# A change to a kernel

A Trainium2 kernel in Tile for eight cores. Each change is traced through the code before it is run; then its result is given, and at the end why.

## The inputs

From the reference program:

~~~python
kernel_name = 'mk_audio_tower_d1_tok_audfeat2048_r4_aa2db9'
~~~

The reference program's inputs, by name, type and shape, before any split over the cores:

~~~text
x: bfloat16 [64, 750, 1]
L0_tok_W: bfloat16 [512, 128]
L0_tok_b: bfloat16 [512]
L0_attn_Wq: bfloat16 [512, 512]
L0_attn_Wk: bfloat16 [512, 512]
L0_attn_Wv: bfloat16 [512, 512]
L0_attn_Wo: bfloat16 [512, 512]
L0_ffn_w_gate_up: bfloat16 [4096, 512]
L0_ffn_w_down: bfloat16 [512, 2048]
~~~

## The kernel

This version passes the check below.

~~~python
import math
import ml_dtypes
import numpy as np
import concourse.bass as bass
from concourse import mybir
from concourse.libnrt import get_dma_mask_from_physical, logical_to_physical_core_id
BF = mybir.dt.bfloat16
F32 = mybir.dt.float32
ACTF = mybir.ActivationFunctionType
ALU = mybir.AluOpType
AX = mybir.AxisListType
ET = mybir.EngineType
NB, NT, D, H, DH = 8, 10, 512, 16, 32
TOK = NB * NT
SR = 104
def input_shard_spec():
    return {
        "x": (("core_a", "core_b", "hbm"), None, None),
        "L0_ffn_w_down": (None, ("core_b", "hbm")),
    }
class Cols:
    def __init__(self):
        self.n, self.parts = 0, []
    def add(self, a):
        full = np.zeros((128, a.shape[1]), np.float32)
        full[: a.shape[0]] = a
        self.parts.append(full)
        s = slice(self.n, self.n + a.shape[1])
        self.n += a.shape[1]
        return s
    def data(self):
        return np.concatenate(self.parts, 1)
def _tables():
    inv = 1.0 / 10000.0 ** (np.arange(0, DH, 2, dtype=np.float64) / DH)
    ang = np.arange(NT, dtype=np.float64)[:, None] * inv[None, :]
    cos = np.concatenate([np.cos(ang), np.cos(ang)], 1).T
    sin = np.concatenate([np.sin(ang), -np.sin(ang)], 1).T
    sc = 1.0 / math.sqrt(DH)
    row_h = np.full(128, -1)
    row_q = np.zeros(128, int)
    for hh in range(2):
        for h in range(4):
            for q in range(NT):
                row_h[hh * 64 + h * NT + q] = hh * 4 + h
                row_q[hh * 64 + h * NT + q] = q
    k = np.arange(NT)
    f, b, s = Cols(), Cols(), Cols()
    C = {}
    C["ropeq"] = f.add(np.tile(np.concatenate([cos, sin], 1) * sc, (4, 1)))
    C["ropek"] = f.add(np.tile(np.concatenate([cos, sin], 1), (4, 1)))
    C["nband"] = b.add(np.where(np.abs(row_q[:SR, None] - k[None, :]) <= 1, 0.0, -1e30))
    C["same"] = b.add(((row_h[:SR, None] == row_h[None, :SR]) & (row_h[:SR, None] >= 0)).astype(float))
    C["tieb"] = s.add(np.tile(-4e-6 * k, NB)[None, :])
    sel = np.zeros((NT, SR))
    for p in range(SR):
        if row_h[p] >= 0:
            sel[row_q[p], p] = 1.0
    C["sel"] = s.add(sel)
    caus = np.where(k[None, :] <= np.arange(NT)[:, None], 0.0, -1e30)
    C["caus"] = s.add(np.tile(caus, (1, NB)))
    bm = np.zeros((TOK, TOK))
    for p in range(TOK):
        bm[p, p // NT * NT : p // NT * NT + NT] = 1.0
    C["bmask"] = b.add(bm)
    return C, f.data(), b.data()[:SR], s.data()[:NT]
def kernel(tc, ins, outs):
    with (
        tc.sbuf_pool(name="sb", bufs=1) as sb,
        tc.psum_pool(name="ps", bufs=1) as ps,
        tc.manual_schedule(engines={ET.PE, ET.Activation, ET.DVE, ET.Pool, ET.SP}),
    ):
        _body(tc, ins, outs, sb, ps)
def _body(tc, ins, outs, sb, ps):
    nc = tc.nc
    G = [list(range(8))]
    QN = 4
    NI = 2048 // QN // 128
    NP = QN - 1
    SH = TOK // 2
    C, fnp, bnp, snp = _tables()
    ftab_d = nc.inline_tensor(fnp, name="ftab")
    stab_d = nc.inline_tensor(snp.astype(ml_dtypes.bfloat16), name="stab")
    btab_d = nc.inline_tensor(bnp.astype(ml_dtypes.bfloat16), name="btab")
    pat = sb.tile([TOK, 128], BF, name="pat")
    xa = ins["x"][:, :, :]
    zeros = sb.tile([128, 512], BF, name="zeros")
    nc.vector.memset(zeros[:], 0.0)
    bcol = sb.tile([128, 4], BF, name="bcol")
    nc.scalar.dma_start(out=bcol[:], in_=ins["L0_tok_b"][:].rearrange("(c p) -> p c", p=128))
    nc.gpsimd.dma_start(out=pat[:], in_=bass.AP(xa.tensor, 0, [[750, NB], [64, NT], [1, 128]]))
    identt = sb.tile([128, 128], BF, name="identt")
    nc.gpsimd.memset(identt[:], 0.0)
    nc.gpsimd.affine_select(
        out=identt[:], in_=identt[:], compare_op=ALU.not_equal, fill=1.0, base=0, pattern=[[-1, 128]], channel_multiplier=1
    )
    ident = identt[:]
    ftab = sb.tile([128, fnp.shape[1]], F32, name="ftab_s")
    nc.gpsimd.dma_start(out=ftab[:], in_=ftab_d[:, :])
    def load_T(name, src):
        rows, cols = src.shape
        t = sb.tile([128, cols // 128, rows], BF, name=name)
        nc.sync.dma_start_transpose(out=t[:], in_=src)
        return t
    def load(name, src):
        t = sb.tile([128, src.shape[0] // 128, src.shape[1]], BF, name=name)
        nc.scalar.dma_start(out=t[:], in_=src.rearrange("(r p) i -> p r i", p=128))
        return t
    wtok = load_T("wtok", ins["L0_tok_W"][:, :])
    wq1n = load("wq1n", ins["L0_attn_Wq"][256:512, :])
    wq = [load_T("wq0", ins["L0_attn_Wq"][0:256, :]), sb.tile([128, 4, 256], BF, name="wq1")]
    wk = [load_T(f"wk{a}", ins["L0_attn_Wk"][a * 256 : a * 256 + 256, :]) for a in range(2)]
    won = sb.tile([128, 4, D], BF, name="won")
    for r in range(2):
        nc.sync.dma_start(
            out=won[:, 2 * r : 2 * r + 2],
            in_=ins["L0_attn_Wo"][256 * r : 256 * r + 256, :].rearrange("(r p) i -> p r i", p=128),
        )
    wv = load_T("wv", ins["L0_attn_Wv"][:, :])
    wgu = ins["L0_ffn_w_gate_up"]
    wg = sb.tile([128, 4, NI * 128], BF, name="wg")
    wu = sb.tile([128, 4, NI * 128], BF, name="wu")
    wdn = sb.tile([128, 4, NI * 128], BF, name="wdn")
    wdr = ins["L0_ffn_w_down"][:, :].rearrange("(r p) i -> p r i", p=128)
    def load_wd(hf):
        nc.sync.dma_start(out=wdn[:, 2 * hf : 2 * hf + 2], in_=wdr[:, 2 * hf : 2 * hf + 2])
    for arm in tc.SwitchCoreId([ET.SP], n=256):
        g0 = arm.logical % QN * (NI * 128)
        load_wd(0)
        load_wd(1)
        nc.sync.dma_start_transpose(out=wg[:], in_=wgu[g0 : g0 + NI * 128, :])
        nc.sync.dma_start_transpose(out=wu[:], in_=wgu[2048 + g0 : 2048 + g0 + NI * 128, :])
    ones = sb.tile([128, 128], BF, name="ones")
    nc.vector.memset(ones[:], 1.0)
    eps = sb.tile([128, 1], F32, name="eps")
    nc.vector.memset(eps[:], 1e-5)
    tiny = sb.tile([1, 2], F32, name="tiny")
    nc.vector.memset(tiny[:], 0.0)
    nc.scalar.preload_act_table_set("natural_log_exp_and_others")
    negd = sb.tile([128, 1], BF, name="negd")
    nc.vector.memset(negd[:], -1.0 / D)
    qb = [sb.tile([128, 2, NB, 4, NT], BF, name=f"qb{a}") for a in range(2)]
    every = sb.tile([SH, 2, 2, 8, 256], BF, name="every")
    for a in range(2):
        nc.gpsimd.memset(qb[a][:], 0.0)
    stab = sb.tile([NT, snp.shape[1]], BF, name="stab_s")
    nc.gpsimd.dma_start(out=stab[:], in_=stab_d[:, :])
    btab = sb.tile([SR, bnp.shape[1]], BF, name="btab_s")
    bmask = btab[0:TOK, C["bmask"]]
    nband = btab[0:SR, C["nband"]]
    tieb = stab[0:1, C["tieb"]]
    xp = sb.tile([128, NP, 4, TOK], BF, name="xp")
    rsp = sb.tile([128, NP, TOK], F32, name="rsp")
    yp = sb.tile([NP * SH, 2, 2, 256], BF, name="yp")
    sel3 = sb.tile([NP * SH, SH], BF, name="sel3")
    nc.gpsimd.tensor_tensor(sel3[:], ident[0 : NP * SH, 0:SH], ident[0 : NP * SH, SH : 2 * SH], ALU.add)
    nc.gpsimd.tensor_tensor(sel3[:], sel3[:], ident[0 : NP * SH, 2 * SH : 3 * SH], ALU.add)
    nc.gpsimd.dma_start(out=btab[:], in_=btab_d[:, :])
    def acc4(name):
        return ps.tile([128, 2, 2, TOK], F32, name=name, tag="mm", bufs=4)
    r0 = ps.tile([TOK, D], F32, name="r0", tag="r", bufs=1)
    def warm(n, cols=320):
        for _ in range(n):
            nc.tensor.matmul(r0[:, 0:cols], lhsT=zeros[:, 0:TOK], rhs=zeros[:, 0:cols], start=True, stop=True)
    wqt = [ps.tile([128, 2, 256], BF, name=f"wqt{i}", tag="mm", bufs=4) for i in range(2)]
    qa, ka = [acc4("q0"), acc4("q1")], [acc4("k0"), acc4("k1")]
    warm(9)
    pt_ps = ps.tile([128, TOK], BF, name="pt_ps", tag="sm", bufs=2)
    nc.tensor.transpose(pt_ps[:], pat[:], ident[0:TOK, 0:TOK])
    warm(1)
    ws = [sb.tile([128, 1], F32, name=f"ws{i}") for i in range(2)]
    wjunk = sb.tile([128, 256], BF, name="wjunk")
    nc.scalar.activation(wjunk[:], wtok[:, 0, 0:256], ACTF.Copy, accum_out=ws[0][:])
    nc.vector.tensor_reduce(out=ws[1][:], in_=wtok[:, 0, 256:512], axis=AX.X, op=ALU.add)
    pT = sb.tile([128, TOK], BF, name="pT")
    nc.scalar.copy(pT[:], pt_ps[:])
    wneg = sb.tile([128, 128], BF, name="wneg")
    nc.vector.scalar_tensor_tensor(
        wneg[:], ws[0][:].broadcast_to([128, 128]), ws[1][:], negd[:].broadcast_to([128, 128]), ALU.add, ALU.mult
    )
    bs_ps = ps.tile([128, 4], F32, name="bs_ps", tag="sm", bufs=2)
    nc.tensor.matmul(bs_ps[:], lhsT=ones[:], rhs=bcol[:], start=True, stop=True)
    bs = sb.tile([128, 1], F32, name="bs")
    nc.vector.tensor_reduce(out=bs[:], in_=bs_ps[:], axis=AX.X, op=ALU.add)
    bcc = sb.tile([128, 4], F32, name="bcc")
    nc.vector.scalar_tensor_tensor(bcc[:], bs[:].broadcast_to([128, 4]), -1.0 / D, bcol[:], ALU.mult, ALU.add)
    def token_T(accs, stop):
        for m in range(4):
            nc.tensor.matmul(
                accs[m // 2][:, m % 2, :],
                lhsT=wtok[:, 0, m * 128 : (m + 1) * 128],
                rhs=pT[:],
                start=(m % 2 == 0),
                stop=False,
                skip_group_check=True,
            )
        for acc in accs:
            nc.tensor.matmul(
                acc[:],
                lhsT=wneg[:],
                rhs=pT[:].unsqueeze(1).broadcast_to([128, 2, TOK]),
                start=False,
                stop=stop,
                skip_group_check=True,
            )
    def rstd(sq, name):
        ss = ps.tile([128, TOK], F32, name=name + "_ss", tag="sm", bufs=2)
        for c in range(4):
            nc.tensor.matmul(ss[:], lhsT=ones[:], rhs=sq[:, c, :], start=(c == 0), stop=(c == 3))
        lv = sb.tile([128, TOK], F32, name=name + "_lv")
        nc.scalar.activation(lv[:], ss[:], ACTF.Ln, scale=1.0 / D, bias=eps[:])
        rs = sb.tile([128, TOK], F32, name=name + "_rs")
        nc.scalar.activation(rs[:], lv[:], ACTF.Exp, scale=-0.5)
        return rs, lv
    hT = [ps.tile([128, 2, TOK], F32, name=f"hT{i}", tag=("h", "sm")[i], bufs=(1, 2)[i]) for i in range(2)]
    token_T(hT, True)
    sq1 = sb.tile([128, 4, TOK], BF, name="sq1")
    xT = sb.tile([128, 4, TOK], BF, name="xT")
    vcopy, scopy = nc.vector.tensor_copy, nc.scalar.copy
    for i in range(2):
        s_ = slice(2 * i, 2 * i + 2)
        nc.vector.tensor_tensor(
            xT[:, s_], hT[i][:], bcc[:, s_].unsqueeze(2).broadcast_to([128, 2, TOK]), ALU.add
        )
    nc.scalar.activation(sq1[:, 0:2], xT[:, 0:2], ACTF.Square)
    nc.vector.tensor_tensor(sq1[:, 2:4], xT[:, 2:4], xT[:, 2:4], ALU.mult)
    for i in range(2):
        for c in range(2):
            for r in range(2):
                n = 2 * i + c
                nc.tensor.transpose(
                    wqt[i][:, c, r * 128 : (r + 1) * 128], wq1n[:, r, n * 128 : (n + 1) * 128], ident
                )
    scopy(wq[1][:, 0:2], wqt[0][:])
    rs1, _ = rstd(sq1, "l1")
    perm = sb.tile([128, 128], BF, name="perm")
    for h in range(2):
        nc.gpsimd.tensor_copy(
            perm[:].rearrange("p (h t d) -> p h t d", t=2, d=16)[:, :, h, :],
            ident.rearrange("p (h t d) -> p h t d", t=2, d=16)[:, :, 1 - h, :],
        )
    def proj(acc, w):
        for m in range(2):
            for c in range(4):
                nc.tensor.matmul(
                    acc[:, 0, m, :], lhsT=w[:, c, m * 128 : m * 128 + 128], rhs=xT[:, c, :], start=(c == 0), stop=(c == 3)
                )
    def rope_tab(eng, tab):
        t = sb.tile([128, 2, NB, NT], F32, name=tab + "_t")
        eng.tensor_tensor(
            t[:],
            ftab[:, C[tab]].rearrange("p (i q) -> p i q", i=2).unsqueeze(2).broadcast_to([128, 2, NB, NT]),
            rs1[:].rearrange("p (b q) -> p b q", b=NB).unsqueeze(1).broadcast_to([128, 2, NB, NT]),
            ALU.mult,
        )
        return t[:].rearrange("p i b q -> p i (b q)").unsqueeze(2).broadcast_to([128, 2, 2, TOK])
    def rope_mul(src, tb, name, eng=nc.vector):
        t = sb.tile([128, 2, 2, TOK], BF, name=name)
        eng.tensor_tensor(t[:], src.unsqueeze(1).broadcast_to([128, 2, 2, TOK]), tb, ALU.mult)
        return t
    def rope_add(acc, t, ps_=slice(0, 128)):
        for i, l_ in enumerate((ident, perm[:])):
            nc.tensor.matmul(acc, lhsT=l_[:, ps_], rhs=t[:, i], start=(i == 0), stop=(i == 1))
    def spread(a, src, copy, gs_):
        for g in gs_:
            gs = slice(32 * g, 32 * g + 32)
            copy(
                qb[a][gs].rearrange("p m b h q -> p (m b) h q")[:, :, g, :],
                src[gs].rearrange("p m (b q) -> p (m b) q", q=NT),
            )
    kT = [sb.tile([128, 2, NB, NT], BF, name=f"kT{a}") for a in range(2)]
    def keys(a, copy):
        copy(kT[a][:].rearrange("p m b q -> p m (b q)"), ka[a][:, 1])
    proj(qa[0], wq[0])
    vcopy(wq[1][:, 2:4], wqt[1][:])
    ropeq = rope_tab(nc.vector, "ropeq")
    ropek = rope_tab(nc.vector, "ropek")
    t0 = rope_mul(qa[0][:, 0], ropeq, "qt0")
    proj(qa[1], wq[1])
    q1s = sb.tile([128, 2, TOK], F32, name="q1s")
    scopy(q1s[:], qa[1][:, 0])
    t1 = rope_mul(q1s[:], ropeq, "qt1", nc.gpsimd)
    proj(ka[0], wk[0])
    proj(ka[1], wk[1])
    rope_add(qa[0][:, 1], t0)
    spread(0, qa[0][:, 1], scopy, range(4))
    t = rope_mul(ka[0][:, 0], ropek, "kt0")
    q1b = ps.tile([128, 2, TOK], F32, name="q1b", tag="h", bufs=1)
    rope_add(ka[0][:, 1], t)
    rope_add(qa[1][0:96, 1], t1, slice(0, 96))
    rope_add(q1b[96:128], t1, slice(96, 128))
    t = rope_mul(ka[1][:, 0], ropek, "kt1")
    keys(0, vcopy)
    spread(1, qa[1][:, 1], scopy, (0, 1, 2))
    spread(1, q1b[:], vcopy, (3,))
    rc1 = sb.tile([TOK, 1], F32, name="rc1")
    nc.scalar.dma_start(out=rc1[:], in_=rs1[0:1, :])
    sel = stab[0:NT, C["sel"]]
    caus = stab[0:NT, C["caus"]]
    bd = sb.tile([128, 4, 128], BF, name="bd")
    bneg = sb.tile([1, 1], F32, name="bneg")
    nc.gpsimd.tensor_scalar(bneg[:], bs[0:1, :], -1.0 / D, None, ALU.mult)
    same = sb.tile([SR, SR], F32, name="same")
    nc.gpsimd.tensor_copy(same[:], btab[0:SR, C["same"]])
    nc.gpsimd.tensor_tensor(
        bd[:],
        ident.unsqueeze(1).broadcast_to([128, 4, 128]),
        bcc[:].unsqueeze(2).broadcast_to([128, 4, 128]),
        ALU.mult,
    )
    scs = [ps.tile([SR, NB, NT], F32, name=f"sc{a}", tag="sm", bufs=2) for a in range(2)]
    for a in range(2):
        nc.tensor.matmul(
            scs[a][:].rearrange("p b k -> p (b k)"), lhsT=sel, rhs=caus, start=True, stop=False, skip_group_check=True
        )
    rope_add(ka[1][:, 1], t)
    keys(1, vcopy)
    def scores(a):
        for m in range(2):
            for b in range(NB):
                nc.tensor.matmul(
                    scs[a][m * 64 : m * 64 + 40, b, :],
                    lhsT=qb[a][:, m, b].rearrange("p h q -> p (h q)"),
                    rhs=kT[a][:, m, b, :],
                    start=False,
                    stop=(m == 1 and b == NB - 1),
                    skip_group_check=True,
                )
    scores(0)
    woc = sb.tile([128, 4, D], BF, name="woc")
    wt = []
    wmp = ps.tile([128, 4], F32, name="wmp", tag="h", bufs=1)
    def wo_turn(c, rs_=range(4)):
        if rs_[0] == 0:
            wt.append(ps.tile([128, D], BF, name=f"wt{c}", tag="mm", bufs=4))
        for r in rs_:
            nc.tensor.transpose(wt[c][:, r * 128 : (r + 1) * 128], won[:, r, c * 128 : (c + 1) * 128], ident)
    wo_turn(0, (0, 1))
    scores(1)
    wo_turn(0, (2, 3))
    wo_turn(1)
    for c in range(4):
        for r in range(4):
            nc.tensor.matmul(
                wmp[:, c : c + 1], lhsT=won[:, r, c * 128 : (c + 1) * 128], rhs=negd[:], start=(r == 0), stop=(r == 3)
            )
    wo_turn(2)
    def bc8(t):
        return t[:].unsqueeze(2).broadcast_to([SR, NB, NT])
    def two(shape, name, dt=F32):
        return [sb.tile(shape, dt, name=f"{name}{a}") for a in range(2)]
    SM, FU = [SR, NB], [SR, NB, NT]
    def softmax_a(src, name, after, edt=F32, mid=None):
        mx, sh, e = two(SM, name + "m"), two(FU, name + "s"), two(FU, name + "e", edt)
        for a in range(2):
            nc.vector.tensor_reduce(out=mx[a][:], in_=src[a][:], axis=AX.X, op=ALU.max)
            if mid and not a:
                mid()
            nc.vector.tensor_tensor(sh[a][:], src[a][:], bc8(mx[a]), ALU.subtract)
            nc.scalar.activation(e[a][:], sh[a][:], ACTF.Exp)
            after(a, sh[a])
        return sh, e
    def softmax_b(e, name, odt, after, mid=None):
        dn, rc, p = two(SM, name + "d"), two(SM, name + "r"), two(FU, name + "p", odt)
        def total(a):
            nc.vector.tensor_reduce(out=dn[a][:], in_=e[a][:], axis=AX.X, op=ALU.add)
        def inverse(a):
            nc.vector.reciprocal(rc[a][:], dn[a][:])
        def scale(a):
            nc.vector.tensor_tensor(p[a][:], e[a][:], bc8(rc[a]), ALU.mult)
            after(a, p[a])
        total(0)
        if mid:
            mid()
        inverse(0)
        total(1)
        scale(0)
        inverse(1)
        scale(1)
        return p
    s2 = two(FU, "s2")
    def band(a, sh):
        nc.gpsimd.tensor_tensor(s2[a][:], sh[:], nband.unsqueeze(1).broadcast_to(FU), ALU.add)
    s1, e1 = softmax_a(scs, "a", band)
    nc.gpsimd.remote_dma_hostgen_rebase()
    v = sb.tile([TOK, D], BF, name="v")
    v_ps = ps.tile([TOK, D], F32, name="v_ps", tag="r", bufs=1)
    def values(cs):
        for c in cs:
            nc.tensor.matmul(v_ps[:], lhsT=xT[:, c, :], rhs=wv[:, c, :], start=(c == 0), stop=(c == 3))
    def col_sum(a, p):
        tsf = tss[a][:].rearrange("p b k -> p (b k)")
        nc.tensor.matmul(tsf, lhsT=same[:], rhs=p[:].rearrange("p b k -> p (b k)"), start=False, stop=True)
        values(((), (1, 2, 3))[a])
    tss = [ps.tile(FU, F32, name=f"ts{a}", tag="sm", bufs=2) for a in range(2)]
    for a in range(2):
        nc.tensor.matmul(
            tss[a][:].rearrange("p b k -> p (b k)"), lhsT=ones[0:1, 0:SR], rhs=tieb, start=True, stop=False
        )
    values((0,))
    p1 = softmax_b(e1, "a", F32, col_sum)
    wo_turn(3)
    wmn = sb.tile([128, 4], F32, name="wmn")
    nc.scalar.copy(wmn[:], wmp[:])
    woneg = sb.tile([128, 4], BF, name="woneg")
    nc.scalar.copy(woneg[:], wmp[:])
    def wo_out(c):
        nc.scalar.activation(woc[:, c, :], wt[c][:], ACTF.Identity, bias=wmn[:, c : c + 1])
    for c in range(3):
        wo_out(c)
    nc.gpsimd.tensor_copy(rsp[0:1, 0, 0:1], p1[0][0:1, 0, 0:1])
    at = [ps.tile([128, 2, TOK], F32, name="at0", tag="mm", bufs=4)]
    h2 = [ps.tile([128, 2, TOK], F32, name=f"h2{i}", tag=("h", "mm")[i], bufs=(1, 4)[i]) for i in range(2)]
    token_T(h2, False)
    for m in range(4):
        nc.tensor.matmul(
            h2[m // 2][:, m % 2, :], lhsT=bd[:, m, :], rhs=ones[:, 0:TOK], start=False, stop=False, skip_group_check=True
        )
    wd = sb.tile([128, NI, D], BF, name="wd")
    wdt = [None, None]
    wdt[0] = ps.tile([128, 2, D], BF, name="wdt0", tag="mm", bufs=4)
    at.append(ps.tile([128, 1, TOK], F32, name="at1", tag="mm", bufs=4))
    wdt[1] = ps.tile([128, 2, D], BF, name="wdt1", tag="r", bufs=1)
    def wd_out(i, t):
        (nc.scalar.copy if i else nc.vector.tensor_copy)(wd[:, 2 * i + t], wdt[i][:, t])
    def wd_turn(i, rs_=range(4)):
        for r in rs_:
            for t in range(2):
                c = 2 * i + t
                nc.tensor.transpose(
                    wdt[i][:, t, r * 128 : (r + 1) * 128], wdn[:, r, c * 128 : (c + 1) * 128], ident
                )
    wd_turn(0, (0, 1))
    mx = two(SM, "hm")
    hot = two(FU, "hot", mybir.dt.uint8)
    def top(a):
        nc.vector.tensor_reduce(out=mx[a][:], in_=tss[a][:], axis=AX.X, op=ALU.max)
    def is_top(a):
        nc.vector.tensor_tensor(hot[a][:], tss[a][:], bc8(mx[a]), ALU.is_ge)
    def keep(a):
        nc.vector.copy_predicated(s2[a][:], hot[a][:], s1[a][:])
    top(0)
    is_top(0)
    top(1)
    keep(0)
    is_top(1)
    _, e2 = softmax_a(s2, "c", lambda a, *_: None, BF, lambda: keep(1))
    nc.scalar.copy(v[:], v_ps[:])
    bmr = sb.tile([TOK, TOK], BF, name="bmr")
    aT = sb.tile([128, 4, TOK], BF, name="aT")
    bm = bmr[:].unsqueeze(1).broadcast_to([TOK, 4, TOK]).rearrange("p h (b q) -> p h b q", b=NB)
    tp = [ps.tile([TOK, SR], BF, name=f"tp{a}", tag="sm", bufs=2) for a in range(2)]
    tps = [sb.tile([TOK, SR], BF, name=f"tps{a}") for a in range(2)]
    def turn(a, p):
        nc.tensor.transpose(tp[a][:], p[:].rearrange("p b k -> p (b k)"), ident[0:SR, 0:SR])
        if a == 0:
            wd_turn(0, (2, 3))
    softmax_b(
        e2, "c", BF, turn, lambda: nc.vector.tensor_scalar(bmr[:], bmask, rc1[:], None, ALU.mult)
    )
    wd_turn(1, (0, 1, 3))
    nc.vector.tensor_copy(tps[0][:], tp[0][:])
    nc.scalar.copy(tps[1][:], tp[1][:])
    wo_out(3)
    at.append(ps.tile([128, 1, TOK], F32, name="at2", tag="sm", bufs=2))
    for m in range(4):
        a, mm, ai = m // 2, m % 2, max(m - 1, 0)
        pb = sb.tile([TOK, 4, NB, NT], BF, name=f"pb{m}")
        src = tps[a][:, mm * 64 : mm * 64 + 40].rearrange("p (h q) -> p h q", h=4)
        nc.vector.tensor_tensor(pb[:], src.unsqueeze(2).broadcast_to([TOK, 4, NB, NT]), bm, ALU.mult)
        for g in range(4):
            h = m * 4 + g
            nc.tensor.matmul(
                at[ai][32 * g : 32 * g + 32, mm if m < 2 else 0, :],
                lhsT=v[:, 32 * h : 32 * h + 32],
                rhs=pb[:, g].rearrange("p b q -> p (b q)"),
                start=True,
                stop=True,
            )
        if m == 1:
            wd_turn(1, (2,))
        if m:
            nc.scalar.copy((aT[:, 0:2], aT[:, 2:3], aT[:, 3:4])[ai], at[ai][:])
    for t in range(2):
        wd_out(0, t)
    for c in range(4):
        for m in range(4):
            nc.tensor.matmul(
                h2[m // 2][:, m % 2, :],
                lhsT=woc[:, c, m * 128 : (m + 1) * 128],
                rhs=aT[:, c, :],
                start=False,
                stop=(m % 2 == 1 and c == 3),
                skip_group_check=True,
            )
    mn = ps.tile([1, TOK], F32, name="mn", tag="sm", bufs=2)
    nc.tensor.matmul(mn[:], lhsT=wneg[:, 0:1], rhs=pT[:], start=True, stop=False)
    for c in range(4):
        nc.tensor.matmul(mn[:], lhsT=woneg[:, c : c + 1], rhs=aT[:, c, :], start=False, stop=(c == 3))
    x2 = sb.tile([128, 4, TOK], BF, name="x2")
    sq2 = sb.tile([128, 4, TOK], BF, name="sq2")
    nc.scalar.copy(x2[:, 0:2], h2[0][:])
    nc.vector.tensor_copy(x2[:, 2:4], h2[1][:])
    nc.scalar.activation(sq2[:, 0:2], h2[0][:], ACTF.Square)
    nc.vector.tensor_tensor(sq2[:, 2:4], x2[:, 2:4], x2[:, 2:4], ALU.mult)
    wd_out(1, 0)
    mrow = sb.tile([1, TOK], F32, name="mrow")
    nc.vector.tensor_scalar(mrow[:], mn[:], bneg[:], -1.0, ALU.add, ALU.mult)
    mean = sb.tile([SH, 2], F32, name="mean")
    for s in range(2):
        nc.sync.dma_start(out=mean[:, s : s + 1], in_=mrow[0:1, s * SH : s * SH + SH])
    def gate_up(w, acc, x, t0, n):
        for t in range(n):
            for c in range(4):
                nc.tensor.matmul(
                    acc[:, t],
                    lhsT=w[:, c, (t0 + t) * 128 : (t0 + t + 1) * 128],
                    rhs=x(c),
                    start=(c == 0),
                    stop=(c == 3),
                )
    def act_in(gp, rs, n, cols, name):
        gs = sb.tile([128, n, cols], F32, name=name + "_gs")
        nc.vector.tensor_tensor(gs[:], gp[:], rs.unsqueeze(1).broadcast_to([128, n, cols]), ALU.mult)
        sg = sb.tile([128, n, cols], F32, name=name + "_sg")
        nc.scalar.activation(sg[:], gs[:], ACTF.Silu)
        return sg
    def act_out(sg, up, n, cols, name):
        hh = sb.tile([128, n, cols], BF, name=name + "_hh")
        nc.vector.tensor_tensor(hh[:], sg[:], up[:], ALU.mult)
        return hh
    with tc.collective(replica_groups=G, shared_outs=[xp[:], rsp[:], yp[:], every[:]], sems=13) as cc:
        s_r, s_l, *s_p = cc.sems
        s_x, s_y, s_g = s_p[:NP], s_p[NP : NP + 4], s_p[NP + 4 :]
        def arms():
            for arm in tc.SwitchCoreId([ET.Pool], n=256):
                src = int(arm) % 128
                def to(lg, arm=arm, src=src):
                    dst = logical_to_physical_core_id(lg, arm.node_id_4)
                    return dst, get_dma_mask_from_physical(src, dst), get_dma_mask_from_physical(dst, src)
                yield arm, arm.logical, to
        sent = {}
        def send(arm, to, out, in_, sem):
            dst, mask, _ = to
            cc.remote_dma(
                out, in_, remote_sem=sem, pid=dst % 8, routing_id=arm.pa.rid, dma_engine_mask=mask, local_sem=s_l
            )
            sent[int(arm)] = sent.get(int(arm), 0) + ones_in(mask)
        def ones_in(m):
            return bin(m).count("1")
        QE = 16
        for arm, lg, to in arms():
            for j in range(NP):
                assert ones_in(to(lg ^ (j + 1))[2]) == QE
                send(arm, to(lg ^ (j + 1)), xp[:, j], x2[:], s_x[j])
        gp = ps.tile([128, NI, TOK], F32, name="gp", tag="mm", bufs=4)
        up = ps.tile([128, NI, TOK], F32, name="up", tag="h", bufs=1)
        gate_up(wg, gp, lambda c: x2[:, c, :], 0, 2)
        rs2, lv2 = rstd(sq2, "l2")
        std2 = sb.tile([128, TOK], F32, name="std2")
        nc.scalar.activation(std2[:], lv2[:], ACTF.Exp, scale=0.5)
        rc2 = sb.tile([SH, 2], F32, name="rc2")
        for s in range(2):
            nc.sync.dma_start(out=rc2[:, s : s + 1], in_=rs2[0:1, s * SH : s * SH + SH])
        nc.scalar.preload_act_table_set("silu_and_others")
        gate_up(wg, gp[:, 2:4], lambda c: x2[:, c, :], 2, 2)
        gate_up(wu, up, lambda c: x2[:, c, :], 0, NI)
        for arm, lg, to in arms():
            for j in range(NP):
                send(arm, to(lg ^ (j + 1)), rsp[:, j], rs2[:], s_r)
        x2s = sb.tile([128, 4, TOK], F32, name="x2s")
        nc.gpsimd.tensor_tensor(x2s[:], x2[:], std2[:].unsqueeze(1).broadcast_to([128, 4, TOK]), ALU.mult)
        cc.wait_inc(s_r, NP * QE, acquire=[rsp[:]])
        sg = act_in(gp, rs2[:], NI, TOK, "own")
        wd_out(1, 1)
        PC = NP * TOK
        gq = [ps.tile([128, 2, PC], F32, name=f"gq{i}", tag="mm", bufs=4) for i in range(NI // 2)]
        for j in range(NP):
            cc.wait_inc(s_x[j], QE, acquire=[xp[:, j]])
            for i, js in (((0, (0,)), (1, (0,))), (), ((0, (1, 2)), (1, (1, 2))))[j]:
                for jj in js:
                    gate_up(wg, gq[i][:, :, jj * TOK : (jj + 1) * TOK], lambda c: xp[:, jj, c, :], 2 * i, 2)
        gs = [sb.tile([128, NI, NP, SH], F32, name=f"gs{s}") for s in range(2)]
        sgq = [sb.tile([128, NI, NP, SH], F32, name=f"sgq{s}") for s in range(2)]
        hq = [[sb.tile([128, 2, NP * SH], BF, name=f"hq{s}{i}") for i in range(2)] for s in range(2)]
        uq = [ps.tile([128, NI, NP * SH], F32, name=f"uq{s}", tag="mm", bufs=4) for s in range(2)]
        def gate_in(i, s):
            ts = slice(s * SH, s * SH + SH)
            nc.vector.tensor_tensor(
                gs[s][:, 2 * i : 2 * i + 2],
                gq[i][:].rearrange("p t (j s q) -> p t j s q", j=NP, s=2)[:, :, :, s],
                rsp[:, :, ts].unsqueeze(1).broadcast_to([128, 2, NP, SH]),
                ALU.mult,
            )
        for s in range(2):
            ts = slice(s * SH, s * SH + SH)
            for i in range(NI // 2):
                gate_in(i, s)
            nc.scalar.activation(sgq[s][:], gs[s][:], ACTF.Silu)
            gate_up(wu, uq[s], lambda c: xp[:, :, c, ts], 0, NI)
        for s in range(2):
            for i in range(NI // 2):
                ts = slice(2 * i, 2 * i + 2)
                nc.vector.tensor_tensor(
                    hq[s][i][:], sgq[s][:, ts].rearrange("p t j q -> p t (j q)"), uq[s][:, ts], ALU.mult
                )
            if s == 0:
                hh = act_out(sg, up, NI, TOK, "own")
        of = outs[0][:, :, :].rearrange("b n d -> (b n) d").rearrange("(r p) d -> p r d", r=8)
        pieces = [(s, f) for f in range(2) for s in range(2)]
        z = sb.tile([128, 4, TOK], BF, name="z")
        def own_start(f):
            return ps.tile([128, 2, TOK], F32, name=f"po{f}", tag="mm", bufs=4)
        def own(f, po, c):
            cs = slice((2 * f + c) * 128, (2 * f + c + 1) * 128)
            for t in range(NI):
                nc.tensor.matmul(
                    po[:, c, :], lhsT=wd[:, t, cs], rhs=hh[:, t, :], start=(t == 0), stop=(t == NI - 1)
                )
        def residual(f, po):
            fs = slice(2 * f, 2 * f + 2)
            nc.vector.tensor_tensor(z[:, fs], po[:], x2s[:, fs], ALU.add)
        ys = sb.tile([NP * SH, 2, 2, 256], BF, name="ys")
        pp = [ps.tile([NP * SH, 256], F32, name=f"pp{i}", tag="mm", bufs=4) for i in range(4)]
        def down(i, t):
            s, f = pieces[i]
            nc.tensor.matmul(
                pp[i][:],
                lhsT=hq[s][t // 2][:, t % 2],
                rhs=wd[:, t, f * 256 : f * 256 + 256],
                start=(t == 0),
                stop=(t == NI - 1),
            )
        def ready(i, copy):
            s, f = pieces[i]
            copy(ys[:, s, f], pp[i][:])
        po0 = own_start(0)
        for i, copy in enumerate((scopy, scopy, scopy, scopy)):
            for t in range(NI):
                down(i, t)
            ready(i, copy)
            if i == 0:
                for c in range(2):
                    own(0, po0, c)
                residual(0, po0)
        for arm, lg, to in arms():
            for i, (s, f) in enumerate(pieces):
                for j in range(NP):
                    js = slice(j * SH, j * SH + SH)
                    send(arm, to(lg ^ (j + 1)), yp[js, s, f], ys[js, s, f], s_y[i])
        po1 = own_start(1)
        sm = [
            [
                ps.tile([SH, 128], F32, name=f"sm{i}{k}", tag=tag, bufs={"r": 1, "h": 1, "sm": 2, "mm": 4}[tag])
                for k, tag in enumerate((("r", "h"), ("sm", "mm"), ("sm", "mm"))[i])
            ]
            for i in range(3)
        ]
        def own_rows(i):
            s, f = pieces[i]
            for c in range(2):
                nc.tensor.matmul(
                    sm[i][c][:], lhsT=z[:, 2 * f + c, s * SH : s * SH + SH], rhs=ident,
                    start=True, stop=False, skip_group_check=True,
                )
        def finish(i):
            s, f = pieces[i]
            cc.wait_inc(s_y[i], NP * QE, acquire=[yp[:, s, f]])
            rc, mean_ = rc2[:, s : s + 1], mean[:, s : s + 1]
            for k, t in enumerate(sm[i]):
                nc.tensor.matmul(
                    t[:], lhsT=sel3[:], rhs=yp[:, s, f, k * 128 : k * 128 + 128], start=False, stop=True, skip_group_check=True
                )
            for k, t in enumerate(sm[i]):
                o_ = every[:, s, f, 0, k * 128 : k * 128 + 128]
                if k:
                    nc.scalar.activation(o_, t[:], ACTF.Identity, scale=rc, bias=mean_)
                else:
                    nc.vector.tensor_scalar(o_, t[:], rc, mean_, ALU.mult, ALU.add)
        own_rows(0)
        finish(0)
        for c in range(2):
            own(1, po1, c)
        residual(1, po1)
        sm.append([ps.tile([SH, 128], F32, name=f"sm3{k}", tag="rh"[k], bufs=1) for k in range(2)])
        for i in range(1, 4):
            own_rows(i)
            finish(i)
        for arm, lg, to in arms():
            r = lg % 8
            for i, (s, f) in enumerate(pieces):
                if r:
                    send(arm, to(lg - r), every[:, s, f, r, :], every[:, s, f, 0, :], s_g[i])
                else:
                    cc.wait_inc(
                        s_g[i], sum(ones_in(to(lg + q)[2]) for q in range(1, 8)), acquire=[every[:, s, f]]
                    )
            cc.wait_inc(s_l, sent[int(arm)], block_collective=True)
        for arm in tc.SwitchCoreId([ET.SP], n=256):
            if arm.logical % 8 == 0:
                for s, f in pieces:
                    nc.sync.dma_start(
                        out=of[s * SH : s * SH + SH, :, f * 256 : f * 256 + 256], in_=every[:, s, f]
                    )
~~~

## The check

Each version is built for the chip and then run in the instruction-level simulator with its race detector on. The run must end, and the outputs must be finite and agree with the reference within bounds. A version can fail by a data race, a semaphore race, a deadlock, NaN or inf, wrong values, a read of memory that it has not written, or a refusal by the build. The simulator fills memory that was never written with NaN and refuses most reads of bytes that still belong to an earlier tile. Tile gives a tile its slot at its first write; tiles of one tag take their slots in the order in which the code first writes them, while other ready work may be reordered; a deadlock over slots is found when the kernel is built. The race detector takes semaphore waits and drains, with what follows from them, as order. Queue order serves between TensorE's matmuls and transposes, except in the row-tile case below; on another engine it does not order a compute instruction's write after an earlier compute instruction's read, whatever the distance. It also counts as data races, when nothing orders them, two engines on one PSUM bank and 32-partition quadrant, reads included; two matmuls from different row tiles of one tiling mode into one bank and quadrant; and two Pool instructions in which different Q7 cores both read or both write the same 16 partitions, the cores being counted from each operand's start partition. A wait on an engine's compute instruction covers its earlier compute instructions. Most reads of SBUF or PSUM bytes last written under another tensor's name are refused, padding included.

## Change 1, to the kernel above

~~~diff
--- before.py
+++ after.py
@@ -51,6 +51,13 @@
     C["nband"] = b.add(np.where(np.abs(row_q[:SR, None] - k[None, :]) <= 1, 0.0, -1e30))
     C["same"] = b.add(((row_h[:SR, None] == row_h[None, :SR]) & (row_h[:SR, None] >= 0)).astype(float))
     C["tieb"] = s.add(np.tile(-4e-6 * k, NB)[None, :])
+    rows = np.flatnonzero(row_h[:SR] >= 0)
+    hsel, qsel = np.zeros((SR, 128)), np.zeros((SR, NT))
+    for p in rows:
+        hsel[p, row_h[p] % 4 * DH : row_h[p] % 4 * DH + DH] = 1.0
+        qsel[p, row_q[p]] = 1.0
+    C["hsel"] = b.add(hsel)
+    C["qsel"] = b.add(qsel)
     sel = np.zeros((NT, SR))
     for p in range(SR):
         if row_h[p] >= 0:
@@ -301,6 +308,8 @@
     nc.gpsimd.tensor_scalar(bneg[:], bs[0:1, :], -1.0 / D, None, ALU.mult)
     same = sb.tile([SR, SR], F32, name="same")
     nc.gpsimd.tensor_copy(same[:], btab[0:SR, C["same"]])
+    hsel = sb.tile([SR, 128], F32, name="hsel")
+    nc.gpsimd.tensor_copy(hsel[:], btab[0:SR, C["hsel"]])
     nc.gpsimd.tensor_tensor(
         bd[:],
         ident.unsqueeze(1).broadcast_to([128, 4, 128]),
@@ -419,7 +428,6 @@
     wdt = [None, None]
     wdt[0] = ps.tile([128, 2, D], BF, name="wdt0", tag="mm", bufs=4)
     at.append(ps.tile([128, 1, TOK], F32, name="at1", tag="mm", bufs=4))
-    wdt[1] = ps.tile([128, 2, D], BF, name="wdt1", tag="r", bufs=1)
     def wd_out(i, t):
         (nc.scalar.copy if i else nc.vector.tensor_copy)(wd[:, 2 * i + t], wdt[i][:, t])
     def wd_turn(i, rs_=range(4)):
@@ -438,35 +446,62 @@
         nc.vector.tensor_tensor(hot[a][:], tss[a][:], bc8(mx[a]), ALU.is_ge)
     def keep(a):
         nc.vector.copy_predicated(s2[a][:], hot[a][:], s1[a][:])
+    nc.scalar.activation(v[:], v_ps[:], ACTF.Identity, scale=rc1[:])
     top(0)
     is_top(0)
     top(1)
     keep(0)
     is_top(1)
-    _, e2 = softmax_a(s2, "c", lambda a, *_: None, BF, lambda: keep(1))
-    nc.scalar.copy(v[:], v_ps[:])
-    bmr = sb.tile([TOK, TOK], BF, name="bmr")
     aT = sb.tile([128, 4, TOK], BF, name="aT")
-    bm = bmr[:].unsqueeze(1).broadcast_to([TOK, 4, TOK]).rearrange("p h (b q) -> p h b q", b=NB)
+    bm = bmask.unsqueeze(1).broadcast_to([TOK, 4, TOK]).rearrange("p h (b q) -> p h b q", b=NB)
     tp = [ps.tile([TOK, SR], BF, name=f"tp{a}", tag="sm", bufs=2) for a in range(2)]
     tps = [sb.tile([TOK, SR], BF, name=f"tps{a}") for a in range(2)]
+    d2, r2, q2 = two(SM, "cd"), two(SM, "cr"), two(FU, "cq")
+    rca = ps.tile([128, 4, TOK], F32, name="rca", tag="r", bufs=1)
+    rcs = sb.tile([128, 4, TOK], F32, name="rcs")
+    def sums(a):
+        nc.vector.tensor_reduce(out=d2[a][:], in_=e2[a][:], axis=AX.X, op=ALU.add)
+    def inverse(a):
+        nc.vector.reciprocal(r2[a][:], d2[a][:])
+        nc.gpsimd.tensor_tensor(
+            q2[a][:], bc8(r2[a]), btab[0:SR, C["qsel"]].unsqueeze(1).broadcast_to(FU), ALU.mult
+        )
+    def spread_out(a):
+        for m in range(2):
+            rs_ = slice(64 * m, 64 * m + 40)
+            nc.tensor.matmul(
+                rca[:, 2 * a + m, :],
+                lhsT=hsel[rs_, :],
+                rhs=q2[a][rs_].rearrange("p b q -> p (b q)"),
+                start=True,
+                stop=True,
+            )
+        nc.scalar.copy(rcs[:, 2 * a : 2 * a + 2], rca[:, 2 * a : 2 * a + 2])
     def turn(a, p):
         nc.tensor.transpose(tp[a][:], p[:].rearrange("p b k -> p (b k)"), ident[0:SR, 0:SR])
+        nc.scalar.copy(tps[a][:], tp[a][:])
         if a == 0:
             wd_turn(0, (2, 3))
-    softmax_b(
-        e2, "c", BF, turn, lambda: nc.vector.tensor_scalar(bmr[:], bmask, rc1[:], None, ALU.mult)
-    )
-    wd_turn(1, (0, 1, 3))
-    nc.vector.tensor_copy(tps[0][:], tp[0][:])
-    nc.scalar.copy(tps[1][:], tp[1][:])
+    _, e2 = softmax_a(s2, "c", lambda a, *_: None, BF, lambda: keep(1))
+    sums(0)
+    inverse(0)
+    for a in range(2):
+        turn(a, e2[a])
+    sums(1)
     wo_out(3)
     at.append(ps.tile([128, 1, TOK], F32, name="at2", tag="sm", bufs=2))
+    def scaled(ai):
+        sl = (slice(0, 2), slice(2, 3), slice(3, 4))[ai]
+        nc.vector.tensor_tensor(aT[:, sl], at[ai][:], rcs[:, sl], ALU.mult)
     for m in range(4):
         a, mm, ai = m // 2, m % 2, max(m - 1, 0)
         pb = sb.tile([TOK, 4, NB, NT], BF, name=f"pb{m}")
         src = tps[a][:, mm * 64 : mm * 64 + 40].rearrange("p (h q) -> p h q", h=4)
         nc.vector.tensor_tensor(pb[:], src.unsqueeze(2).broadcast_to([TOK, 4, NB, NT]), bm, ALU.mult)
+        if m == 0:
+            inverse(1)
+        if m == 1:
+            spread_out(0)
         for g in range(4):
             h = m * 4 + g
             nc.tensor.matmul(
@@ -477,11 +512,14 @@
                 stop=True,
             )
         if m == 1:
-            wd_turn(1, (2,))
-        if m:
-            nc.scalar.copy((aT[:, 0:2], aT[:, 2:3], aT[:, 3:4])[ai], at[ai][:])
-    for t in range(2):
-        wd_out(0, t)
+            spread_out(1)
+        if m == 2:
+            scaled(0)
+    wdt[1] = ps.tile([128, 2, D], BF, name="wdt1", tag="r", bufs=1)
+    wd_turn(1)
+    scaled(1)
+    scaled(2)
+    wd_out(0, 0)
     for c in range(4):
         for m in range(4):
             nc.tensor.matmul(
@@ -502,6 +540,7 @@
     nc.vector.tensor_copy(x2[:, 2:4], h2[1][:])
     nc.scalar.activation(sq2[:, 0:2], h2[0][:], ACTF.Square)
     nc.vector.tensor_tensor(sq2[:, 2:4], x2[:, 2:4], x2[:, 2:4], ALU.mult)
+    wd_out(0, 1)
     wd_out(1, 0)
     mrow = sb.tile([1, TOK], F32, name="mrow")
     nc.vector.tensor_scalar(mrow[:], mn[:], bneg[:], -1.0, ALU.add, ALU.mult)
~~~

### Trace

1. The hunks, in order.
 - `_tables`: `hsel` (104x128) and `qsel` (104x10) are added to the b table, which goes into `btab`.
 - A Pool copy of `hsel` into a new F32 SBUF tile [104,128].
 - `wdt[1]` (tag "r") is allocated later.
 - `v` is now written with `scale=rc1[:]`, earlier; `bmr` is removed; `bm` comes from `bmask`.
 - New SBUF tiles `cd`, `cr`, `cq`, `rcs`; new PSUM tile `rca` [128,4,80] F32, tag "r".
 - New helpers `sums`, `inverse`, `spread_out`, `scaled`; the second `softmax_b` is gone; `turn` transposes raw `e2` and copies `tps` on ScalarE.
 - The m loop calls `inverse(1)`, `spread_out(0)`, `spread_out(1)`, `scaled(0)`; then come `wd_turn(1)`, `scaled(1)`, `scaled(2)`, `wd_out(0, 0)`.
 - `wd_out(0, 1)` moves behind `sq2`.

2. Tables. For p=0, row_h=0, so `hsel[0, 0:32]` is 1 and `qsel[0,0]` is 1. For p=50 row_h is -1 and both rows stay zero. For p=103 (hh=1, h=3, q=9) row_h=7, and 7 % 4 * 32 = 96, so columns 96:128 are 1. `Cols.add` pads 104 rows to 128 and `b.data()[:SR]` cuts back. `btab` takes its width from `bnp.shape[1]`, so it grows with the table. The values 0 and 1 are exact in bf16.

3. Algebra of the delayed division. `q2[p,b,k] = r2[p,b] * (k == q_p)`. The product `hsel.T @ q2` gives, for channel 32*h+d and column (b,q), the reciprocal of the denominator of head h, batch b, query q. Slice `2 * a + m` matches the loop's m = 2a+mm, and `scaled` uses slices 0:2, 2:3, 3:4 just as `aT` had. The key-side factor `rc1` was on `bmr`'s partition axis, which is the key token, and `v`'s partition axis is also the key token. Moving it is value-neutral apart from bf16 rounding.

4. Are idle rows harmful? Rows 40:64 of `e2` come from a score tile whose first matmul (`lhsT=sel`, 104 columns) writes all 104 rows with zeros there, so they are finite. `spread_out` reads rows 0:40 and 64:104 only, and `src` in the m loop reads the same columns of `tps`. No NaN source appears.

5. Names and first writes. `e2` is a local bound by `softmax_a` before `sums(0)` is called, so the closure finds it. `d2` is written in `sums`, `r2` and `q2` in `inverse`; both run before each use: `inverse(0)` before the loop and `inverse(1)` at m=0, `spread_out(0)` and `(1)` at m=1. `rcs[:, 0:2]` is written by `spread_out(0)`, `rcs[:, 2:4]` by `spread_out(1)`, before `scaled(0)` at m=2. The names `cd0` and `cr0` would have belonged to the deleted `softmax_b(..., "c")`, so there is no duplicate.

6. Tag "r", one slot: `v_ps`, then `rca`, then `wdt1`, later `sm00` and `sm30`. `v_ps` has its reader, the ScalarE activation, queued before `rca`'s first write. `rca` has two ScalarE readers, both queued in m=1, before `wd_turn(1)` first writes `wdt1`. PE's wait at `wdt1` is on ScalarE copies that need only `spread_out` matmuls already issued, so no cycle forms. Tag "sm": `tp0`, `tp1`, then `at2`; the `tps` copies stand in `turn`, ahead of the m=3 write. Tag "mm" keeps its order at0, h21, wdt0, at1, gp; `wd_out(0, 1)` still precedes `gp`'s first write.

7. Operand legality. Pool touches `r2`, `btab`, `q2` and `hsel` only, all SBUF. `scaled` on VectorE has one PSUM input (`at`) and one SBUF input (`rcs`). `rca` uses 4*80*4 = 1280 bytes, inside one 2 KiB bank. Both matmul operands are F32. The operand starts, partitions 0 and 64, are legal row positions.

8. What does `spread_out` do on the array? For m=0, `rs_ = slice(0, 40)`: `lhsT=hsel[0:40, :]`, K=40, 128 output columns, out `rca[:, 0, :]`. For m=1, `rs_ = slice(64, 104)`: K=40 starting at partition 64, out `rca[:, 1, :]`. The Trainium skill's TensorE page takes the row tile position from where `lhsT` and `rhs` start in SBUF. K=40 does not fit 32 rows, so the first sits in the 64-row tile at 0 and the second in the 64-row tile at 64: two row tiles of one tiling mode, each covering all 128 output columns.

9. Are these two ordered, or apart in PSUM? Outputs are columns 0:80 and 80:160 of one 1280-byte tile, so the same bank, on all four quadrants. The statements stand back to back in `for m in range(2)`, with no other engine's access between them; the ScalarE copy comes only after both. The skill's PSUM page says that two TensorE writes from different row tiles into one bank and quadrant collide, disjoint columns notwithstanding. Queue order on TensorE is the only relation between them, and the check excepts row tiles from that. Disjoint columns therefore do not save the pair.

10. Does the earlier kernel have the same shape elsewhere? `scores` places outputs at `m * 64`, but its `lhsT` has all 128 partitions, so those differ by column tile, not row tile. The `at` matmuls use K=80 from partition 0. The pair in step 8 is new. It repeats for a=1 on columns 160:320, where the ScalarE copy of the first half lies between the a=0 and a=1 groups; Tile tracks that bank within the tensor, so PE against ScalarE is ordered. The m=0/m=1 pair is not helped by it.

11. Remaining neighbours. `wd_out(0, 0)` and `(0, 1)` still precede the down projection's reads of `wd`. The new `v` scaling reads `rc1`, filled by a DMA that Tile tracks. Nothing in the collective changes.

12. Weighing. Numbers, slots and names hold. The fault is in `spread_out`: two matmuls from row tiles 0 and 64 into the one bank of `rca` with nothing ordering them, on every schedule, since both sit adjacent on the PE queue. The forecast is a data race report of the PSUM-bank kind, ahead of any value comparison. The residual doubt is whether the builder gives K=40 at partition 0 the 64-row mode.

Verdict before the run: it fails with a data race (chance of passing: 8 in 100).

### Result

The version failed with a data race.

~~~text
concourse.bass_interp.WorkerRaceCondition: Worker process crashed during simulation: 1 (exit code 1), 2 (exit code 1), 3 (exit code 1), 4 (exit code 1), 5 (exit code 1), 6 (exit code 1), 7 (exit code 1), 8 (exit code 1)
Worker 1 raised bass_rust.PsumBankConflict: PSUM bank conflict (core 0): PE WRITE(rca_1496) and the earlier PE WRITE(rca_1496) both use PSUM bank 0, partitions 0-31, and nothing orders them: the earlier instruction is PE instruction #339 and engine PE is only synchronized with PE instructions through #320. PSUM collision: two Tensor Engine matmuls from different row tiles (stationary operands at SBUF partitions 0 and 64, tiling mode 64x128) write the same PSUM bank quadrant (partitions 0-127 and 0-127) without ordering. The PE array runs different row tiles of one tiling mode concurrently; on  [cut]
Prior Instruction I-1535 :  PE Matmult wait:S[Pool_88]>=17 out=[dt.float32@rca_1496_set:[[320, 128], [1, 80]]] in=[dt.float32@cq0_1494_set:[[80, 40], [1, 80]], dt.float32@hsel_1326_set:[[128, 40], [1, 128]]] start_tensor_calc=True stop_tensor_calc=True tile_size=(64, 128) tile_position=(0, 0)  layer=timed_kernel
Current Instruction I-1536 :  PE Matmult out=[dt.float32@rca_1496_set+80:[[320, 128], [1, 80]]] in=[dt.float32@cq0_1494_set+5120:[[80, 40], [1, 80]], dt.float32@hsel_1326_set+8192:[[128, 40], [1, 128]]] start_tensor_calc=True stop_tensor_calc=True tile_size=(64, 128) tile_position=(64, 0)  update:S[PE_88]+=6 layer=timed_kernel
Prior Instruction Traceback:
File "kernel.py", line 79, in kernel
_body(tc, ins, outs, sb, ps)
File "kernel.py", line 504, in _body
spread_out(0)
File "kernel.py", line 472, in spread_out
nc.tensor.matmul(
~~~

## Trying a fix

Steps 8 and 9 found this fault. The message's two PE writes of `rca_1496` are the m=0 and m=1 matmuls of `spread_out(0)`: stationary operands at partitions 0 and 64, mode 64x128, bank 0, unordered. Both must use one row tile, since the PSUM tags already claim all eight banks.

~~~diff
--- before.py
+++ after.py
@@ -53,7 +53,7 @@
     C["tieb"] = s.add(np.tile(-4e-6 * k, NB)[None, :])
     rows = np.flatnonzero(row_h[:SR] >= 0)
-    hsel, qsel = np.zeros((SR, 128)), np.zeros((SR, NT))
+    hsel, qsel = np.zeros((SR, 256)), np.zeros((SR, NT))
     for p in rows:
-        hsel[p, row_h[p] % 4 * DH : row_h[p] % 4 * DH + DH] = 1.0
+        hsel[p, row_h[p] * DH : row_h[p] * DH + DH] = 1.0
         qsel[p, row_q[p]] = 1.0
     C["hsel"] = b.add(hsel)
@@ -309,5 +309,5 @@
     same = sb.tile([SR, SR], F32, name="same")
     nc.gpsimd.tensor_copy(same[:], btab[0:SR, C["same"]])
-    hsel = sb.tile([SR, 128], F32, name="hsel")
+    hsel = sb.tile([SR, 256], F32, name="hsel")
     nc.gpsimd.tensor_copy(hsel[:], btab[0:SR, C["hsel"]])
     nc.gpsimd.tensor_tensor(
@@ -469,9 +469,8 @@
     def spread_out(a):
         for m in range(2):
-            rs_ = slice(64 * m, 64 * m + 40)
             nc.tensor.matmul(
                 rca[:, 2 * a + m, :],
-                lhsT=hsel[rs_, :],
-                rhs=q2[a][rs_].rearrange("p b q -> p (b q)"),
+                lhsT=hsel[:, m * 128 : m * 128 + 128],
+                rhs=q2[a][:].rearrange("p b q -> p (b q)"),
                 start=True,
                 stop=True,
~~~

Each `spread_out` matmul now contracts all 104 rows from partition 0, so queue order serves. Columns 128*m onward of `hsel` are nonzero only for heads of half m, so the sums are unchanged. Rows 40:64 now enter, with denominators of at least about 1 and zero table entries, hence finite zeros. `hsel` grows by 512 bytes per partition and `btab` by 256. A second fault that the crash hid, or bf16 rounding of the scaled `v`, is the remaining risk. Chance of passing: 86 in 100.

The patched version passed the check.

The pass confirms that both matmuls of each `spread_out` call now share a row tile, so queue order serves, and that the zeros in `hsel` select the heads correctly; the patched version was not run on a chip. This cures the fault. Given up are the 40-row contractions and their row-tile concurrency. "Both must use one row tile" is too strong: a wait between the two matmuls, or separate banks for them, would also do.

## Why change 1 failed

Queue order on TensorE does not serve between different row tiles of one tiling mode that write one PSUM bank and quadrant; the check's text and the Trainium skill's PSUM page both give this rule. Before the change the normalization ran on VectorE in `softmax_b`, and every stationary operand in the kernel started at partition 0. A chip would be harmed: the skill page measured error 1004 at four or more fp32 columns per matmul, and these write 80 (this kernel on a chip: not run).

The trace in hindsight. The forecast was right, and by the real cause. Steps 8 and 9 decided it, and they hold.

One remark in step 6 is false, though the outcome does not turn on it: for tag "mm" it lists the order of the `tile()` calls. Slots go by first write, and that order is h21 (`token_T(h2, False)`), wdt0 (`wd_turn(0, (0, 1))`), then at0 and at1 in the m loop, then gp.

The result settles the doubt left in step 12: K=40 at partition 0 does get the 64-row mode. The patched version supports steps 3 and 5 and the rest of step 6, since the algebra, names and slots stay as they were apart from how `hsel` selects the heads. It also bears out step 4's finding that the idle rows are finite, since its matmuls now read rows 40:64 of `q2` as well.

To carry over. When a change adds matmuls whose stationary operands are partition slices, compare the row tile each start and height gives, and check whether matmuls from different row tiles of one tiling mode write the same PSUM bank and quadrant with no wait between them; disjoint columns and queue order do not separate them.
